# A change to a kernel

A Trainium2 kernel in raw Bass. Each change is traced through the code before it is run; then its result is given, and at the end why.

## The inputs

From the reference program:

~~~python
kernel_name = 'mk_conv_attn_hybrid_d4_conv_nchw512_r4_70652c'
~~~

The reference program's inputs, by name, type and shape:

~~~text
x: float32 [16, 128, 28, 28]
L0_conv_first_factor: float32 [32, 128]
L0_conv_core_tensor: float32 [32, 32, 3, 3]
L0_conv_last_factor: float32 [128, 32]
L0_conv_bias: float32 [128]
L1_conv_w_sieve1: float32 [128, 128]
L1_conv_w_sieve2: float32 [128, 128]
L1_conv_w_source: float32 [128, 128]
L1_conv_w_lin: float32 [128, 128]
L2_attn_Wq: float32 [128, 128]
L2_attn_Wk: float32 [128, 128]
L2_attn_Wv: float32 [128, 128]
L2_attn_Wo: float32 [128, 128]
L2_ffn_Ws: float32 [128, 8]
L2_ffn_bs: float32 [8]
L2_ffn_W1: float32 [8, 128, 512]
L2_ffn_b1: float32 [8, 512]
L2_ffn_W2: float32 [8, 512, 128]
L2_ffn_b2: float32 [8, 128]
L3_attn_w_qkv: float32 [128, 384]
L3_attn_b_qkv: float32 [384]
L3_attn_w_out: float32 [128, 128]
L3_attn_b_out: float32 [128]
L3_ffn_gate_weight: float32 [16, 128]
L3_ffn_w1: float32 [16, 512, 128]
L3_ffn_w2: float32 [16, 128, 512]
~~~

## The kernel

This version passes the check below. Parts that the changes do not touch are left out, as marked.

~~~python
import numpy as np
import concourse.bass as bass
from concourse import mybir
from contextlib import ExitStack
fp32 = mybir.dt.float32
bf16 = mybir.dt.bfloat16
i32 = mybir.dt.int32
ALU = mybir.AluOpType
ACT = mybir.ActivationFunctionType
AX = mybir.AxisListType
P = 128
B = 16
HW = 28
S = HW * HW
# ... lines 15 to 42 left out
def conv_stage(nc, a, R):
    x_v = a["x"].rearrange("b c h w -> c b (h w)")
    KW, RQ = 3, 32
    ROWS = HW // 2
    with ExitStack() as stack:
# ... lines 48 to 103 left out
        def fill(op, h, s_done):
            for g in range(KW):
                lo = max(ROWS * h, g - 1)
                hi = min(ROWS * (h + 1), HW - 1 + g)
                dst = z3[g * RQ:(g + 1) * RQ, lo + 1 - g:hi + 1 - g, 1:HW + 1]
                src = pa[0][g * RQ:(g + 1) * RQ, h, (lo - ROWS * h) * HW:(hi - ROWS * h) * HW]
                ins = op(dst, src.rearrange("p (r w) -> p r w", w=HW))
# ... lines 111 to 119 left out
        with nc.Block() as block:
            @block.sync
            def _(sp):
                for g in range(KW):
                    sp.dma_start(ft3[:, g, :], a["first_t"]).then_inc(s_w, 16)
                for dst, name in ((core, "core_t"), (lastT, "last_t"), (bias, "conv_bias"), (gavg, "gavg"),
                                  (sv1, "sieve1_t"), (sv2, "sieve2_t"), (srcw, "source_t"), (linw, "lin_t")):
                    sp.dma_start(dst[:], a[name]).then_inc(s_w, 16)
                sp.dma_start(R[:, 0, :], x_v[:, 0, :]).then_inc(s_x, 16)
                with sp.Fori(1, B) as i:
                    sp.wait_ge(s_x, 16 * i)
                    sp.dma_start(R[:, bass.ds(i, 1), :], x_v[:, bass.ds(i, 1), :]).then_inc(s_x, 16)
            @block.tensor
            def _(pe):
# ... lines 134 to 142 left out
                def product(w, src, dst):
                    for h in range(2):
                        ins = nc.tensor.matmul(dst[0:w.shape[1], h, 0:HS], w, half(src, h), start=True, stop=True)
# ... lines 146 to 259 left out
PIECES = 3
Q_SLOTS = (0, 0, 1, 1, 0, 2)
K_SLOTS = (0, 1, 0, 1, 2, 0)
D_HEADS, D_DIM = 16, 8
V16 = 4 * (P + D_DIM)
SEG = 256
# ... lines 266 to 277 left out
def attn_inputs(nc, a, R, qd, kd, vd, names, dilated):
    heads, dim = (D_HEADS, D_DIM) if dilated else (A_HEADS, A_DIM)
    chunks = D_CHUNKS if dilated else [(c * P, P) for c in range(S // P)]
    with ExitStack() as stack:
        m = Mem(nc, stack, "qkv_d" if dilated else "qkv")
        two = range(2)
# ... lines 284 to 297 left out
        piece = [[m.sb(f"piece{j}{t}", [P, PIECES, S], bf16) for t in two] for j in two]
# ... lines 299 to 327 left out
        s_stored = [m.sem(f"qkv_stored{j}") for j in two]
        NST = 4 if dilated else 3
        STORED = 16 * NST
# ... lines 331 to 338 left out
        with nc.Block() as block:
            @block.sync
            def _(sp):
                for dst, name in zip([center, var_w, spread] + w, ["center", "var_w", "spread"] + names["w"]):
                    sp.dma_start(dst[:], a[name]).then_inc(s_w, 16)
# ... lines 344 to 349 left out
                for j in two:
                    sp.sem_inc(s_stored[j], STORED)
                with sp.Fori(0, PAIRS) as i:
                    for j in two:
                        img = 2 * i + j
                        for t, dst in enumerate((qd, kd)):
                            sp.wait_ge(s_p3, 4 * i + 4 + 2 * j + t + 1)
                            sp.dma_start(dst[:, :, bass.ds(img, 1), :].rearrange("p c b s -> c p (b s)"),
                                         piece[j][t][:, :, :]).then_inc(s_stored[j], 16)
                        sp.wait_ge(s_vc, 2 * i + 1 + j + 1)
                        if dilated:
                            sp.dma_start(vd[0][bass.ds(img, 1), :, :].rearrange("b k n -> (b k) n"),
                                         v[j][:, :, :, :].rearrange("k c h d -> k (c h d)")).then_inc(s_stored[j], 16)
                            sp.dma_start(vd[1][bass.ds(img, 1), :, :].rearrange("b k n -> (b k) n"),
                                         v16[j][:, :, :].rearrange("k h d -> k (h d)")).then_inc(s_stored[j], 16)
                        else:
                            sp.dma_start(vd[0][bass.ds(img, 1), :, :].rearrange("b k n -> (b k) n"),
                                         v[j][:, :, :, :].rearrange("k c h d -> k (c h d)")).then_inc(s_stored[j], 16)
                for j in two:
                    sp.wait_ge(s_stored[j], STORED * (PAIRS + 1))
            @block.gpsimd
            def _(pool):
# ... lines 372 to 384 left out
                def project(img, i, j, norm_next):
                    for t in two:
                        pool.wait_ge(s_p2, 2 * img + t + 1)
                        nc.gpsimd.tensor_tensor(piece[j][t][:, 2, :], rest[j][t][:], piece[j][t][:, 1, :],
# ... lines 389 to 391 left out
            def _(pe):
                pe.wait_ge(s_w, 16 * WEIGHTS)
                pe.sem_inc(s_v, 1)
                def product(lhs, src, dst):
                    for lo, hi in ((0, BANK), (BANK, S)):
                        ins = nc.tensor.matmul(dst[:, lo:hi], lhs[:], src[:, lo:hi], start=True, stop=True)
# ... lines 398 to 441 left out
            def _(act):
# ... lines 443 to 451 left out
                def project(img, i, j, norm_next):
                    norm_next()
                    act.wait_ge(s_stored[j], STORED * i + STORED)
                    for t in two:
                        act.wait_ge(s_q, 2 * img + t + 1)
                        if dilated:
                            ins = nc.scalar.activation(piece[j][t][:, 0, :], pqk[t][:, 0:S], ACT.Identity, bias=qk_bias[t][:])
                        else:
                            ins = nc.scalar.activation(piece[j][t][:, 0, :], pqk[t][:, 0:S], ACT.Copy)
                        ins.then_inc(s_p1, 1)
                    for t in two:
                        act.wait_ge(s_r, 2 * img + t + 3)
                        nc.scalar.activation(piece[j][t][:, 1, :], rest[j][t][:], ACT.Copy).then_inc(s_p2, 1)
                    if not dilated:
                        act.wait_ge(s_v, img + 2)
                        src = pqk[0][:, 0:full * P].rearrange("k (c h d) -> k c h d", c=full, d=dim)
                        nc.scalar.activation(v[j][:, 0:full, :, 0:dim], src, ACT.Copy).then_inc(s_va, 1)
                run(act, norm, project)
            @block.vector
            def _(dve):
# ... lines 472 to 495 left out
                def project(img, i, j, last):
# ... lines 497 to 499 left out
                    for t in two:
                        dve.wait_ge(s_p1, 2 * img + t + 1)
                        dve.wait_ge(s_p3, 2 * img + t + 1)
                        if dilated:
                            ins = nc.vector.scalar_tensor_tensor(rest[j][t][:], pqk[t][:, 0:S], qk_bias[t][:], piece[j][t][:, 0, :], ALU.add, ALU.subtract)
                        else:
                            ins = nc.vector.tensor_tensor(rest[j][t][:], pqk[t][:, 0:S], piece[j][t][:, 0, :], ALU.subtract)
# ... lines 507 to 509 left out
                    if dilated:
                        dve.wait_ge(s_v, img + 2)
                        dve.wait_ge(s_stored[j], STORED * i + STORED)
# ... lines 513 to 518 left out
                    else:
                        dve.wait_ge(s_va, img + 1)
                        src = pqk[0][:, full * P:(full + 1) * P].rearrange("k (h d) -> k h d", d=dim)
                        nc.vector.tensor_tensor(v[j][:, full, 0:4, 0:dim], src[:, 0:4, :], keep[:, 0:4, :], ALU.mult)
                        nc.vector.tensor_tensor(v[j][:, full, 4:8, 1:], src[:, 4:8, :], keep[:, 4:8, :], ALU.mult).then_inc(s_vc, 1)
# ... lines 524 to 579 left out
def attention(nc, a, R, qd, kd, vd):
# ... lines 581 to 634 left out
    with ExitStack() as stack:
        m = Mem(nc, stack, "attn")
        two = range(2)
# ... lines 638 to 663 left out
        on = m.sb("on", [P, S])
# ... lines 665 to 689 left out
        with nc.Block() as block:
            @block.sync
            def _(sp):
                def load(img, g):
                    for slots, src, dst in ((Q_SLOTS, qd, q), (K_SLOTS, kd, k_)):
                        for r, p in enumerate(slots):
                            s = src[p, 64 * g:64 * g + 64, bass.ds(img.e, 1), :].rearrange("(h d) b s -> d h (b s)", d=A_DIM)
                            sp.dma_start(dst[img.side][g][r * A_DIM:(r + 1) * A_DIM, :, :], s).then_inc(s_ld[img.side][g], 16)
                def load_v(img):
                    sp.dma_start(v[img.side][:, :, :].rearrange("k c n -> k (c n)"),
                                 vd[0][bass.ds(img.e, 1), :, :].rearrange("b k n -> (b k) n")).then_inc(s_vl[img.side], 16)
                load(Turn(0), 0)
                load(Turn(0), 1)
                for dst, name in ((wo, "L2_wo"), (den_c, "L2_den_c"), (den_b, "L2_den_b"), (side_of, "L2_side"), (own, "L2_own"), (ident32, "ident"), (pick32, "L2_pick")):
                    sp.dma_start(dst[:], a[name]).then_inc(s_w, 16)
# ... lines 705 to 870 left out
                        if x == ("turn", 0):
                            nxt.wait(dve, s_mr[0], lambda e: 16 * MROWS * e)
                        if x == ("turn", 1):
                            t.wait(dve, s_mr[1], lambda e: 16 * MROWS * e)
                        if lo is not None:
                            dve.wait_ge(s_fill, pos + 1)
                        if x[0] == "max":
                            g, i = divmod(x[1], GM)
                            into = mx[:, g, i // HEADS4, i % HEADS4:i % HEADS4 + 1] if i < GM - 1 else mxl[:, g:g + 1]
                            nc.vector.tensor_reduce(into, rot[b][:, :, 0:HS], AX.XY, ALU.max).then_inc(s_free, 1)
                        if x[0] == "turn":
                            nc.vector.tensor_copy(mt[x[1]][:, 0:FULL * P], rot[b][0:MROWS * 4, 0, 0:FULL * P // 2].bitcast(bf16))
                            nc.vector.tensor_copy(mt[x[1]][:, FULL * P:S], rot[b][0:MROWS * 4, 1, 0:16]).then_inc(s_free, 1)
                        if x[0] == "compact":
                            nc.vector.reciprocal(rec[:], rot[b][:, 0, 0:BLK]).then_inc(s_free, 1)
                        if x[0] == "den":
                            dve.wait_ge(s_oc, prv.e + 1)
                            nc.vector.tensor_tensor(halves(on[:]), rot[b][:, :, 0:HS], halves(o_both[:]), ALU.mult).then_inc(s_free, 1)
                        if x[0] == "add":
                            r = halves(R[:, prv.e, :])
                            nc.vector.tensor_tensor(r, rot[b][:, :, 0:HS], r, ALU.add).then_inc(s_free, 1)
                pipe.run(dve, do)
OWN = 2 * SEG + 16
def dilated_inputs(nc, a, R, qd, kd, vd):
    with ExitStack() as stack:
        m = Mem(nc, stack, "qkv_d")
        two = range(2)
        w = [m.sb(f"w{n}", [P, 3, P]) for n in range(3)]
        qk_bias = [m.sb(f"qk_bias{t}", [P, 1]) for t in two]
        v_bias = m.sb("v_bias", [P, P])
        eps = m.sb("eps_ln", [P, 1])
        center = m.sb("center", [P, P])
        var_w = m.sb("var_w", [P, 32])
        spread = m.sb("spread", [P, 4, P])
        xc = m.sb("xc", [P, S])
        sq = m.sb("sq", [P, S])
        std = m.sb("std_t", [P, BLK])
        rin = m.sb("rin", [P, BLK])
        xn = [m.sb(f"xn{j}", [P, S]) for j in two]
        rest = [[m.sb(f"rest{j}{t}", [P, OWN]) for t in two] for j in two]
        piece = [[m.sb(f"piece{j}{t}", [P, PIECES, OWN], bf16) for t in two] for j in two]
        v = [m.sb(f"v{j}", [P, 4, D_HEADS, D_DIM + 1]) for j in two]
        v16 = [m.sb(f"v16_{j}", [16, V16]) for j in two]
        pc = m.ps("centred", [P, 2 * BANK])
        pr = m.ps("rstd_rows", [P, 2 * BANK])
        pqk = [m.ps(f"qk{t}", [P, 2 * BANK]) for t in two]
        s_w = m.sem("qkv_weights")
        s_xc = m.sem("centred_ready")
        s_xcc = m.sem("centred_copied")
        s_sq = m.sem("square_ready")
        s_var = m.sem("var_ready")
        s_std = m.sem("std_ready")
        s_rin = m.sem("rstd_ready")
        s_rb = m.sem("rstd_rows_ready")
        s_xn = m.sem("xn_ready")
        s_q = m.sem("qk_ready")
        s_v = m.sem("v_ready")
        s_p1 = m.sem("first_piece_ready")
        s_r = m.sem("rest_ready")
        s_p2 = m.sem("second_piece_ready")
        s_p3 = m.sem("third_piece_ready")
        s_vc = m.sem("v_copied")
# ... lines 933 to 939 stand in the diff
            with eng.Fori(0, PAIRS - 1) as i:
                for j in two:
                    project(2 * i + j, i, j, lambda: norm(2 * i + j + 1, False))
            project(B - 2, PAIRS - 1, 0, lambda: norm(B - 1, False))
            project(B - 1, PAIRS - 1, 1, lambda: None)
        with nc.Block() as block:
            @block.sync
            def _(sp):
                for dst, name in zip([center, var_w, spread] + w, ["center", "var_w", "spread", "L3_wq", "L3_wk", "L3_wv"]):
                    sp.dma_start(dst[:], a[name]).then_inc(s_w, 16)
                for t, name in enumerate(("L3_bq", "L3_bk")):
                    sp.dma_start(qk_bias[t][:], a[name]).then_inc(s_w, 16)
                sp.dma_start(v_bias[:], a["L3_bv"].broadcast_to([P, P])).then_inc(s_w, 16)
                for j in two:
                    sp.sem_inc(s_stored[j], STORED)
                with sp.Fori(0, PAIRS) as i:
                    for j in two:
# ... lines 957 to 964 stand in the diff
                        sp.dma_start(vd[1][bass.ds(img, 1), :, :].rearrange("b k n -> (b k) n"), v16[j][:]).then_inc(s_stored[j], 16)
                for j in two:
                    sp.wait_ge(s_stored[j], STORED * (PAIRS + 1))
            @block.gpsimd
            def _(pool):
                pool.sem_inc(s_p3, 4)
                for j in two:
                    nc.gpsimd.memset(v16[j][:], 0.0)
                    ins = nc.gpsimd.memset(v[j][:, :, :, D_DIM:D_DIM + 1], 1.0)
                ins.then_inc(s_set, 1)
                def project(img, i, j, norm_next):
                    for t in two:
                        pool.wait_ge(s_p2, 2 * img + t + 1)
                        nc.gpsimd.tensor_tensor(piece[j][t][:, 2, :], rest[j][t][:], piece[j][t][:, 1, :],
                                                ALU.subtract).then_inc(s_p3, 1)
                run(pool, lambda n, first: None, project)
            @block.tensor
            def _(pe):
                pe.wait_ge(s_w, 16 * WEIGHTS)
                pe.sem_inc(s_v, 1)
                def centre(src, dst):
                    for lo, hi in ((0, BANK), (BANK, S)):
                        ins = nc.tensor.matmul(dst[:, lo:hi], center[:], src[:, lo:hi], start=True, stop=True)
                    return ins
                def product(lhs, src, dst):
                    nc.tensor.matmul(dst[:, 0:SEG], lhs[:, 0, :], src[:, 0:SEG], start=True, stop=True)
                    for par in two:
                        nc.tensor.matmul(dst[:, SEG:2 * SEG], lhs[:, 1 + par, :], src[:, SEG + SEG * par:2 * SEG + SEG * par], start=(par == 0), stop=(par == 1))
                    return nc.tensor.matmul(dst[:, 2 * SEG:OWN], lhs[:, 0, :], src[:, 3 * SEG:S], start=True, stop=True)
                def norm_steps(n, first):
                    if not first:
                        pe.wait_ge(s_xcc, n)
                    centre(R[:, n, :], pc).then_inc(s_xc, 1)
                    yield
                    pe.wait_ge(s_sq, n + 1)
                    for r in range(4):
                        ins = nc.tensor.matmul(pr[32 * r:32 * r + 32, 0:BLK], var_w[:], sq[:, r * BLK:(r + 1) * BLK], start=True, stop=True)
                    ins.then_inc(s_var, 1)
                    yield
                    pe.wait_ge(s_rin, n + 1)
                    for r, lo, hi in SPREADS:
                        ins = nc.tensor.matmul(pr[:, lo:hi], spread[:, r, :], rin[:, lo - r * BLK:hi - r * BLK], start=True, stop=True)
                    ins.then_inc(s_rb, 1)
                    yield
                def project(img, i, j, norm_next):
                    steps_ = norm_next()
                    step = lambda: next(steps_) if steps_ is not None else None
                    step()
                    pe.wait_ge(s_xn, img + 1)
                    pe.wait_ge(s_vc, img + 1)
                    product(w[0], xn[j], pqk[0]).then_inc(s_q, 1)
                    step()
                    pe.wait_ge(s_r, 2 * img + 2)
                    product(w[1], xn[j], pqk[1]).then_inc(s_q, 1)
                    step()
                    pe.wait_ge(s_r, 2 * img + 3)
                    for c in two:
                        nc.tensor.matmul(pqk[0][:, c * P:(c + 1) * P], xn[j][:, c * P:(c + 1) * P], w[2][:, 0, :], start=True, stop=True)
                    for c in two:
                        for par in two:
                            at = SEG + SEG * par + c * P
                            nc.tensor.matmul(pqk[0][:, (2 + c) * P:(3 + c) * P], xn[j][:, at:at + P], w[2][:, 1 + par, :], start=(par == 0), stop=(par == 1))
# ... lines 1027 to 1035 left out
            def _(act):
# ... lines 1037 to 1044 left out
                def project(img, i, j, norm_next):
                    norm_next()
                    act.wait_ge(s_stored[j], STORED * i + STORED)
                    for t in two:
                        act.wait_ge(s_q, 2 * img + t + 1)
                        nc.scalar.activation(piece[j][t][:, 0, :], pqk[t][:, 0:OWN], ACT.Identity, bias=qk_bias[t][:]).then_inc(s_p1, 1)
                    for t in two:
                        act.wait_ge(s_r, 2 * img + t + 3)
                        nc.scalar.activation(piece[j][t][:, 1, :], rest[j][t][:], ACT.Copy).then_inc(s_p2, 1)
                run(act, norm, project)
            @block.vector
            def _(dve):
# ... lines 1057 to 1075 left out
                def project(img, i, j, last):
# ... lines 1077 to 1079 left out
                    for t in two:
                        dve.wait_ge(s_p1, 2 * img + t + 1)
                        dve.wait_ge(s_p3, 2 * img + t + 1)
                        nc.vector.scalar_tensor_tensor(rest[j][t][:], pqk[t][:, 0:OWN], qk_bias[t][:], piece[j][t][:, 0, :], ALU.add, ALU.subtract).then_inc(s_r, 1)
# ... lines 1084 to 1086 left out
                    dve.wait_ge(s_stored[j], STORED * i + STORED)
                    vb = v_bias[:].rearrange("k (h d) -> k h d", d=D_DIM)
                    src = pqk[0][:, 0:4 * P].rearrange("k (c h d) -> k c h d", c=4, d=D_DIM)
                    for c in range(4):
                        nc.vector.tensor_tensor(v[j][:, c, :, 0:D_DIM], src[:, c], vb, ALU.add)
                    dst = v16[j][:, :].rearrange("k (g x) -> k g x", g=4)[:, :, 0:P].rearrange("k g (j s) -> k g j s", s=32)[:, :, :, 0:D_DIM]
                    nc.vector.tensor_tensor(dst, pqk[0][0:16, 4 * P:5 * P].rearrange("k (g j d) -> k g j d", g=4, d=D_DIM),
                                            v_bias[0:16, :].rearrange("k (g j d) -> k g j d", g=4, d=D_DIM), ALU.add).then_inc(s_vc, 1)
# ... lines 1095 to 1104 left out
def dilated_attention(nc, a, R, qd, kd, vd):
# ... lines 1106 to 1141 left out
    with ExitStack() as stack:
        m = Mem(nc, stack, "dil")
        two = range(2)
# ... lines 1145 to 1148 left out
        side_of = m.sb("side_of", [P, GROUPS])
        ones16 = m.sb("ones16", [P, GROUPS, 32])
        ident = m.sb("ident", [P, P], bf16)
        ident32 = m.sb("ident32", [P, P])
        zeros = m.sb("zeros", [P, 1])
        one = m.sb("one", [P, 1])
        mask_max = m.sb("mask_max", [16, 256])
        mask_exp = m.sb("mask_exp", [16, 256])
        q = [[m.sb(f"q{s}{g}", [D_KR, 8, OWN], bf16) for g in two] for s in two]
        k_ = [[m.sb(f"k{s}{g}", [D_KR, 8, OWN], bf16) for g in two] for s in two]
        v = [m.sb(f"v{s}", [P, 4, D_HEADS * (D_DIM + 1)]) for s in two]
        v16 = [m.sb(f"v16_{s}", [P, V16]) for s in two]
        e_ = m.sb("exps", [P, NP, BANK])
        e16 = m.sb("exps16", [P, 256])
        sm = m.sb("masked_scores", [16, 256])
        sm_max = m.sb("masked_for_max", [16, 256])
        mx = m.sb("mx", [P, D_HEADS, 4])
        mx16 = m.sb("mx16", [16, D_HEADS])
        neg_rest = m.sb("neg_rest", [P, 2, 4, 8])
        neg16 = m.sb("neg16", [16, 2, D_HEADS])
        zero = m.sb("zero", [P, 4, 8])
        mp = [m.sb(f"mp{b}", [P, 4, MROWS, 8], bf16) for b in two]
        mp16 = m.sb("mp16", [P, 2, MROWS, 8], bf16)
        mt = [m.sb(f"mt{b}", [MROWS * 8, OWN], bf16) for b in two]
        o = [m.sb(f"o{gr}", [P, BANK]) for gr in range(GROUPS)]
        o_part = m.sb("o_part", [P, GROUPS, BANK])
        o_sum = [m.sb(f"o_sum{x}", [P, BANK]) for x in two]
        rec = m.sb("rec", [P, P])
        floor16 = m.sb("floor16", [P, 16])
        rec16 = m.sb("rec16", [P, 16])
        on = m.sb("on", [P, BANK])
        on16 = m.sb("on16", [P, 16])
        sbank = [m.ps(f"sbank{b}", [P, BANK]) for b in range(3)]
        acc = m.ps("acc", [P, BANK])
        rot = [m.ps(f"rot{b}", [P, 2, BANK]) for b in two]
        s_w = m.sem("weights")
        s_z = m.sem("zeroed")
        s_ones = m.sem("ones_rows_set")
        s_zp = m.sem("zeroed_by_pool")
        s_set = m.sem("constants_set")
        s_ld = [[m.sem(f"qk_loaded{s}{g}") for g in two] for s in two]
        s_vl = [m.sem(f"v_loaded{s}") for s in two]
        s_mr = [m.sem(f"max_rows_loaded{b}") for b in two]
        s_fill = m.sem("rot_filled")
        s_free = m.sem("rot_free")
        s_sc = m.sem("scores_ready")
        s_ex = m.sem("exps_ready")
        s_e16 = m.sem("exps16_ready")
        s_mx16 = m.sem("mx16_ready")
        s_c16 = m.sem("context16_chain")
        s_on16 = m.sem("context16_normed")
        s_av = m.sem("weighed_groups")
        s_o = m.sem("context_taken")
        s_op = m.sem("context_part_ready")
        s_oc = m.sem("contexts_joined")
        s_mp = m.sem("max_pieces_ready")
        s_ch = m.sem("max_chain")
        LOADS = 16 * 2 * len(Q_SLOTS)
        WEIGHTS = 16 * 9
        with nc.Block() as block:
            @block.sync
            def _(sp):
# ... lines 1211 to 1217 stand in the diff
                                 vd[0][bass.ds(img.e, 1), :, :].rearrange("b k n -> (b k) n")).then_inc(s_vl[img.side], 16)
                    sp.dma_start(v16[img.side][0:16, :], vd[1][bass.ds(img.e, 1), :, :].rearrange("b k n -> (b k) n")).then_inc(s_vl[img.side], 16)
                sp.wait_ge(s_zp, 1)
                sp.wait_ge(s_z, 1)
                load(Turn(0), 0)
                load(Turn(0), 1)
                for dst, name in ((wo, "L3_wo"), (b_out, "L3_bo"), (den_c, "L3_den_c"), (den_b, "L3_den_b"), (side_of, "L3_side"), (ones16, "L3_ones16"),
                                  (ident32, "ident"), (mask_max, "mask_max"), (mask_exp, "mask_exp")):
                    sp.dma_start(dst[:], a[name]).then_inc(s_w, 16)
                load(Turn(1), 0)
                load(Turn(1), 1)
                def do(t):
                    nxt = t.plus(1)
                    if t.lo < 0:
                        load_v(nxt)
                    for (x, pos, b, lo) in pipe.turn(t):
                        if x == ("load", 0) and t.lo < B - 1:
                            t.wait(sp, s_o, lambda e: 4 * e)
                            t.wait(sp, s_on16, lambda e: e)
                            load_v(nxt)
                        if x[0] == "turn":
                            g = x[1]
                            img = nxt if g == 0 else t
                            sp.wait_ge(s_free, pos + 1)
                            for r in range(MROWS):
                                sp.dma_start(q[img.side][g][QROWS + r:QROWS + r + 1, :, :], mt[g][8 * r:8 * r + 8, :]).then_inc(s_mr[g], 16)
                        if x[0] == "load" and t.lo < B - 2:
                            g = x[1]
                            sp.wait_ge(s_ex, D_UN * t.e + D_UN // 2 * (g + 1))
                            sp.wait_ge(s_e16, t.e + 1)
                            load(t.plus(2), g)
                pipe.run(sp, do, peel=2)
            @block.gpsimd
            def _(pool):
                for g in two:
                    nc.gpsimd.memset(k_[1][g][0:QROWS, :, :].bitcast(fp32), 0.0)
                    nc.gpsimd.memset(q[1][g][0:QROWS, :, :].bitcast(fp32), 0.0)
                nc.gpsimd.memset(mp16[:], 0.0)
                nc.gpsimd.memset(zero[:], 0.0).then_inc(s_zp, 1)
                pool.wait_ge(s_zp, 1)
                pool.wait_ge(s_w, WEIGHTS)
                def do(t):
                    n = 6 * (t.e + 1)
                    for (x, pos, b, lo) in pipe.turn(t):
                        im = image_of(t, x)
                        def split(c, src, rest, piece, zero_):
                            ch = Chain(pool, s_ch, 9 * (t.e + 1) + 3 * c, 3)
                            ch.link(nc.gpsimd.tensor_tensor(rest(0), zero_, src, ALU.subtract))
                            ch.link(nc.gpsimd.tensor_tensor(piece(0), rest(0), zero_, ALU.add))
                            ch.link(nc.gpsimd.tensor_tensor(rest(1), rest(0), piece(0), ALU.subtract))
                            ch.done()
                            nc.gpsimd.tensor_tensor(piece(1), rest(1), zero_, ALU.add).then_inc(s_mp, 1)
                            pool.wait_ge(s_mp, n + 2 * c + 1)
                            nc.gpsimd.tensor_tensor(piece(2), rest(1), piece(1), ALU.subtract).then_inc(s_mp, 1)
                        if x[0] == "max" and x[1] in (7, 15):
                            g = x[1] // 8
                            pool.wait_ge(s_free, pos + 1)
                            split(1 + g, mx[:, 8 * g:8 * g + 8, :].rearrange("k h c -> k c h"), lambda r: neg_rest[:, r], lambda p: mp[g][:, :, p, :], zero[:])
                        if x[0] == "max16":
                            pool.wait_ge(s_mx16, t.e + 2)
                            split(0, mx16[:, :].rearrange("k (g h) -> k g h", g=2), lambda r: neg16[:, r, :].rearrange("k (g h) -> k g h", g=2), lambda p: mp16[0:16, :, p, :], zero[0:16, 0:2, :])
# ... lines 1279 to 1292 left out
            def _(pe):
                def do(t):
                    nxt = t.plus(1)
                    for (x, pos, b, lo) in pipe.turn(t):
# ... lines 1297 to 1323 left out
                        if x[0] == "max16":
                            pe.wait_ge(s_ld[nxt.side][1], LOADS * (nxt.half + 1))
                            for h in range(D_HEADS):
                                ins = nc.tensor.matmul(rot[b][0:16, 0, 16 * h:16 * h + 16], q[nxt.side][h // 8][0:QROWS, h % 8, 2 * SEG:OWN],
                                                       k_[nxt.side][h // 8][0:QROWS, h % 8, 2 * SEG:OWN], start=True, stop=True)
# ... lines 1329 to 1338 left out
                        if x[0] == "weigh":
# ... lines 1340 to 1344 left out
                            for seg in two:
                                for kc in two:
                                    for j in range(4):
                                        at = (4 * gr + j) * (D_DIM + 1) - D_DIM * gr
# ... lines 1349 to 1364 left out
                        if x[0] == "score16":
                            pe.wait_ge(s_mr[1], 16 * MROWS * (t.e + 1))
                            for h in range(D_HEADS):
                                ins = nc.tensor.matmul(rot[b][0:16, 0, 16 * h:16 * h + 16], k_[t.side][h // 8][:, h % 8, 2 * SEG:OWN],
                                                       q[t.side][h // 8][:, h % 8, 2 * SEG:OWN], start=True, stop=True)
# ... lines 1370 to 1380 left out
                        if x[0] == "add":
# ... lines 1382 to 1384 left out
                            for bank, at, w, src in parts:
                                ins = nc.tensor.matmul(rot[b][:, bank, at:at + (16 if (bank, at) == (1, SEG) else SEG)], wo[:, w, :], src, start=True, stop=True)
# ... lines 1387 to 1389 left out
            def _(act):
                def do(t):
                    pos16 = None
                    for (x, pos, b, lo) in pipe.turn(t):
                        im = image_of(t, x)
                        if x[0] == "score":
# ... lines 1396 to 1399 left out
                            nc.scalar.activation(e_[:, k % NP, :], sbank[k % 3][:], ACT.Exp, scale=D_DIM ** -0.5).then_inc(s_ex, 1)
                        if x[0] == "score16":
                            pos16 = pos
                        if x[0] == "exp16":
                            act.wait_ge(s_free, pos16 + 1)
                            t.wait(act, s_on16, lambda e: e)
                            nc.scalar.activation(e16[0:16, :], sm[:], ACT.Exp, scale=D_DIM ** -0.5).then_inc(s_e16, 1)
# ... lines 1407 to 1413 left out
                for s in two:
                    for g in two:
                        ins = nc.scalar.activation(k_[s][g][QROWS:D_KR, :, :], zeros[QROWS:D_KR, 0:1].rearrange("p (h s) -> p h s", h=1).broadcast_to([MROWS, 8, OWN]),
# ... lines 1417 to 1420 left out
            def _(dve):
# ... lines 1422 to 1431 left out
                def do(t):
                    nxt, prv = t.plus(1), t.plus(-1)
                    for (x, pos, b, lo) in pipe.turn(t):
# ... lines 1435 to 1444 left out
                        if x[0] == "turn":
                            nc.vector.tensor_copy(mt[x[1]][:, 0:2 * SEG], rot[b][0:MROWS * 8, 0, 0:SEG].bitcast(bf16))
                            nc.vector.tensor_copy(mt[x[1]][:, 2 * SEG:OWN], rot[b][0:MROWS * 8, 1, 0:8].bitcast(bf16)).then_inc(s_free, 1)
# ... lines 1448 to 1462 left out
                        if x[0] == "add":
                            y = rot[b][:, :, :].rearrange("p c n -> p (c n)")
                            for dst, src in checkerboard(R[:, prv.e, :], y):
                                ins = nc.vector.scalar_tensor_tensor(dst, src, b_out[:], dst, ALU.add, ALU.add)
# ... lines 1467 to 1482 left out
def route(nc, a, R, ex, names, xs, table, stage, early, s_early, positions=None, gates=None, counts=None, gates_t=None):
    E, K = ex.n, ex.picks
    with ExitStack() as stack:
        m = Mem(nc, stack, stage)
        two = range(2)
# ... lines 1488 to 1493 left out
        before = m.sb("before", [TOK, P], bf16)
# ... lines 1495 to 1591 left out
        with nc.Block() as block:
            @block.sync
            def _(sp):
                loads = [(center, "center"), (var_w, "var_w"), (spread, "spread"), (router, names["w"]), (ident, "ident"), (before32, "before"), (region, f"region{E}"), (rev, f"rev{E}"),
                         (iota, f"iota{E}")]
                for dst, name in loads:
                    sp.dma_start(dst[:], a[name]).then_inc(s_w, 16)
# ... lines 1599 to 1605 left out
                for dst, src in early:
                    sp.dma_start(dst, src).then_inc(s_early, 16)
# ... lines 1608 to 1613 left out
                for e in range(E):
                    row = sp.value_load(fill[0:1, e:e + 1], min_val=0, max_val=E * REGION - TILE)
                    sp.dma_start(xs[bass.ds(row, TILE), :], zrow[:]).then_inc(s_zero, 16)
                sp.wait_ge(s_zero, 16 * (ex.spare + E))
            @block.gpsimd
            def _(pool):
                pool.wait_ge(s_set, 1)
                pool.sem_inc(s_hold, 1)
                with pool.Fori(0, PAIRS) as i:
                    for j in two:
# ... lines 1624 to 1627 left out
                        for k in range(K):
                            for c in range(NCH):
                                pool.indirect_dma_start(xs, bass.IndirectOffsetOnAxis(ap=posi[j][:, k, c:c + 1], axis=0),
# ... lines 1631 to 1634 left out
            def _(pe):
                pe.wait_ge(s_w, 16 * WEIGHTS)
                pe.wait_ge(s_set, 1)
                def product(lhs, src, dst):
                    for lo, hi in ((0, BANK), (BANK, S)):
                        ins = nc.tensor.matmul(dst[:, lo:hi], lhs[:], src[:, lo:hi], start=True, stop=True)
# ... lines 1641 to 1721 left out
            def _(dve):
# ... lines 1723 to 1744 left out
                def assign(img, j, last):
                    ch = Chain(dve, s_ch, LINKS * img, LINKS)
                    def first_max(src, mx_, out):
                        ch.link(nc.vector.tensor_reduce(mx_, src, AX.X, ALU.max))
                        ch.link(nc.vector.tensor_tensor(eq[:], src, over(mx_), ALU.is_equal))
# ... lines 1750 to 1862 left out
def first_tiles(sp, ex, table, xs, x, s_x):
    for t in range(AHEAD):
        row = sp.value_load(table[0:1, 0, t:t + 1], min_val=0, max_val=ex.rows - TILE)
        sp.dma_start(x[t][:], xs[bass.ds(row, TILE), :]).then_inc(s_x[t], 16)
def move_tiles(sp, ex, t, table, xs, x, s_x, s_px):
# ... lines 1868 to 1872 left out
    row = sp.value_load(table[0:1, 0, bass.ds(t.t + AHEAD, 1)], min_val=0, max_val=ex.rows - TILE)
    sp.dma_start(x[q][:], xs[bass.ds(row, TILE), :]).then_inc(s_x[q], 16)
def experts_gelu(nc, a, xs, ys, table, w1, w2, s_early):
# ... lines 1876 to 1878 left out
    with ExitStack() as stack:
        m = Mem(nc, stack, "gelu")
        two = range(2)
        bl = [m.sb("b1_lanes", [P, E * FF // P]), m.sb("b2_lanes", [P, E])]
        br = [m.sb("b1_rest", [P, 2, E * FF // P]), m.sb("b2_rest", [P, 2, E])]
        bp = [m.sb("b1_lane_pieces", [P, PIECES, E * FF // P], bf16), m.sb("b2_lane_pieces", [P, PIECES, E], bf16)]
        b1 = m.sb("b1_pieces", [PIECES, E * FF], bf16)
        b2 = m.sb("b2_pieces", [PIECES, E * P], bf16)
        ones = m.sb("ones", [PIECES, TILE], bf16)
# ... lines 1888 to 1896 left out
        py = [m.ps(f"py{n}", [P, BANK]) for n in two]
# ... lines 1898 to 1912 left out
        with nc.Block() as block:
            @block.sync
            def _(sp):
# ... lines 1916 to 1919 left out
                for p in range(PIECES):
                    sp.dma_start(b1[p:p + 1, :].rearrange("o (k n) -> o k n", k=P), bp[0][:, p, :]).then_inc(s_b, 16)
                    sp.dma_start(b2[p:p + 1, :].rearrange("o (k n) -> o k n", k=P), bp[1][:, p, :]).then_inc(s_b, 16)
                def tile(t):
                    move_tiles(sp, ex, t, table, xs, x, s_x, s_px)
                    if t.lo >= 2:
                        sp.wait_ge(s_y, t.t - 1)
                        sp.dma_start(ys[bass.ds(t.t * TILE - 2 * TILE, TILE), :], y[t.lo % 2][:]).then_inc(s_st[t.lo % 2], 16)
# ... lines 1928 to 1932 left out
            def _(pe):
                pe.wait_ge(s_w, 16)
                pe.wait_ge(s_early, 16 * 2 * E)
                pe.wait_ge(s_b, 16 * 2 * PIECES)
# ... lines 1937 to 1943 left out
                def tile(t_):
# ... lines 1945 to 1947 left out
                    if lo < NT:
                        e = pe.value_load(table[0:1, 1, bass.ds(t, 1)], min_val=0, max_val=E - 1)
                        if lo >= 2:
                            pe.wait_ge(s_h, t - 1)
                        nc.tensor.matmul(ph[n][:, :], ones[:], b1[:, bass.ds(e * FF, FF)], start=True, stop=False)
                        pe.wait_ge(s_xT, t + 1)
                        nc.tensor.matmul(ph[n][:, :], xT[n][:], w1[:, bass.ds(e, 1), :].rearrange("p o f -> p (o f)"), start=False, stop=True).then_inc(s_ph, 1)
# ... lines 1955 to 1961 left out
                    if lo >= 2:
                        e = pe.value_load(table[0:1, 1, bass.ds(t - 2, 1)], min_val=0, max_val=E - 1)
                        if lo >= 4:
                            pe.wait_ge(s_y, t - 3)
                        nc.tensor.matmul(py[n][:, 0:P], ones[:], b2[:, bass.ds(e * P, P)], start=True, stop=False)
                        pe.wait_ge(s_hT, t - 1)
                        for c in range(4):
                            ins = nc.tensor.matmul(py[n][:, 0:P], hT[n][:, c, :], w2[:, bass.ds(e, 1), c, :].rearrange("p o d -> p (o d)"), start=False, stop=(c == 3))
# ... lines 1970 to 2016 left out
def combine(nc, a, R, ys, positions, gates):
    with ExitStack() as stack:
        m = Mem(nc, stack, "combine")
        two = range(2)
# ... lines 2021 to 2035 left out
        with nc.Block() as block:
# ... lines 2037 to 2040 left out
            def _(pool):
# ... lines 2042 to 2044 left out
                with pool.Fori(0, PAIRS) as i:
                    for j in two:
# ... lines 2047 to 2051 left out
                        for c in range(NCH):
                            pool.indirect_dma_start(yg[j][:, c, :], None, ys, bass.IndirectOffsetOnAxis(ap=idx[j][:, c:c + 1], axis=0)).then_inc(s_g[j], 16)
# ... lines 2054 to 2079 left out
def experts_silu(nc, a, xs, table, counts, ymean, w1, s_early):
# ... lines 2081 to 2083 left out
    with ExitStack() as stack:
        m = Mem(nc, stack, "silu")
        two = range(2)
# ... lines 2087 to 2116 left out
        with nc.Block() as block:
# ... lines 2118 to 2129 left out
            def _(pe):
# ... lines 2131 to 2139 left out
                def tile(t_):
                    t, lo, n = t_.t, t_.lo, t_.lo % 2
                    turn(t + 1, lo + 1, t_.fours + (1 if lo % NX < NX - 1 else 2))
                    if lo < NT:
                        e = pe.value_load(table[0:1, 1, bass.ds(t, 1)], min_val=0, max_val=E - 1)
# ... lines 2145 to 2147 left out
                        nc.tensor.matmul(ph[n][:, :], xT[n][:], w1[:, bass.ds(e, 1), :].rearrange("p o f -> p (o f)"), start=True, stop=True).then_inc(s_ph, 1)
# ... lines 2149 to 2172 left out
            def _(dve):
                nc.vector.memset(acc[:], 0.0)
                nc.vector.memset(onesc[:], 1.0).then_inc(s_z, 1)
                dve.wait_ge(s_z, 1)
                def copy_x(t, lo):
                    if lo < NT:
                        dve.wait_ge(s_px, t + 1)
                        if lo >= 2:
                            dve.wait_ge(s_ph, t - 1)
                        nc.vector.tensor_copy(xT[lo % 2][:], px[lo % 2][:, 0:TILE]).then_inc(s_xT, 1)
                def tile(t_):
                    t, lo, n = t_.t, t_.lo, t_.lo % 2
                    copy_x(t + 1, lo + 1)
                    if 1 <= lo <= NT:
                        e = dve.value_load(table[0:1, 1, bass.ds(t - 1, 1)], min_val=0, max_val=E - 1)
                        dve.wait_ge(s_h, t)
                        if lo >= 2:
                            dve.wait_ge(s_acc, t - 1)
                        part = acc[:, bass.ds(e, 1), :].rearrange("p o f -> p (o f)")
                        nc.vector.tensor_tensor(part, h[1 - n][:], part, ALU.add).then_inc(s_acc, 1)
                copy_x(0, 0)
                run_tiles(dve, NT, tile)
                dve.wait_ge(s_w, 32)
                ch = Chain(dve, s_ch, 0, 4)
                ch.link(nc.vector.tensor_scalar(cnt[:], counts[:], 1.0, None, ALU.max))
                ch.link(nc.vector.reciprocal(rcnt[:], cnt[:]))
                ch.link(nc.vector.tensor_tensor(scaled[:], only[:], rcnt[:, :].rearrange("p (o e) -> p o e", o=1).broadcast_to([P, E, E]), ALU.mult))
                dve.wait_ge(s_sum, 1)
                ch.link(nc.vector.tensor_copy(sums[:, :, :].rearrange("p e c -> p (e c)"), psum_[:, 0:4 * E]))
                for c in range(4):
                    ins = nc.vector.tensor_tensor(mean[:, :, c, :], scaled[:], sums[:, :, c:c + 1].broadcast_to([P, E, E]), ALU.mult)
                ins.then_inc(s_mean, 1)
                dve.wait_ge(s_y, 1)
                nc.vector.tensor_copy(ymean[:], pm[0:E, 0:P]).then_inc(s_z, 1)
                dve.wait_ge(s_z, 2)
def finish(nc, R, gates_t, ymean, out):
    out_v = out.rearrange("b c h w -> c b (h w)")
    with ExitStack() as stack:
        m = Mem(nc, stack, "finish")
        pa = [m.ps(f"pa{j}", [P, 2, BANK]) for j in range(4)]
        s_p = m.sem("product_ready")
        s_add = m.sem("added")
        s_out = m.sem("result_stored")
        with nc.Block() as block:
            @block.tensor
            def _(pe):
                with pe.Fori(0, B // 4) as i:
                    for j in range(4):
                        pe.wait_ge(s_add, 4 * i + j + 1)
                        for h in range(2):
                            ins = nc.tensor.matmul(pa[j][:, h, 0:HS], ymean[:], gates_t[:, 4 * i + j, h * HS:(h + 1) * HS], start=True, stop=True)
                        ins.then_inc(s_p, 1)
            @block.vector
            def _(dve):
                dve.sem_inc(s_add, 4)
                with dve.Fori(0, B // 4) as i:
                    for j in range(4):
                        dve.wait_ge(s_p, 4 * i + j + 1)
                        r = R[:, 4 * i + j, :].rearrange("p (h n) -> p h n", h=2)
                        nc.vector.tensor_tensor(r, pa[j][:, :, 0:HS], r, ALU.add).then_inc(s_add, 1)
            @block.sync
            def _(sp):
                with sp.Fori(0, PAIRS) as i:
                    sp.wait_ge(s_add, 2 * i + 6)
# ... lines 2237 to 2244 stand in the diff
    dilated_attention(nc, a, R, qd, kd, (vd, v16))
def routed_gelu(nc, a, R):
    xs = nc.dram_tensor("gelu_rows", (GELU.rows, P), fp32, kind="Internal").ap()
    ys = nc.dram_tensor("gelu_out_rows", (GELU.tiles * TILE, P), fp32, kind="Internal").ap()
    with ExitStack() as stack:
        m = Mem(nc, stack, "gelu_route")
        table = m.sb("table", [1, 2, GELU.tiles], i32)
        positions = m.sb("positions", [TOK, B, NCH], i32)
        gates = m.sb("gates", [TOK, B, NCH])
        w1 = m.sb("w1", [P, GELU.n, FF])
        w2 = m.sb("w2", [P, GELU.n, 4, P])
        s_early = m.sem("expert_weights")
        early = [(w1[:, e, :], a["L2_w1"][e]) for e in range(GELU.n)]
        early += [(w2[:, e, :, :], a["L2_w2"][e].rearrange("(c f) d -> f c d", c=4)) for e in range(GELU.n)]
        route(nc, a, R, GELU, dict(w="L2_router", b="L2_router_b"), xs, table, "r1", early, s_early, positions=positions, gates=gates)
        experts_gelu(nc, a, xs, ys, table, w1, w2, s_early)
        combine(nc, a, R, ys, positions, gates)
def routed_silu(nc, a, R, out):
    xs = nc.dram_tensor("silu_rows", (SILU.rows, P), fp32, kind="Internal").ap()
    with ExitStack() as stack:
        m = Mem(nc, stack, "silu_route")
        table = m.sb("table", [1, 2, SILU.tiles], i32)
        counts = m.sb("counts", [P, SILU.n])
        gates_t = m.sb("gates_t", [SILU.n, B, S])
        ymean = m.sb("ymean", [SILU.n, P])
        w1 = m.sb("w1", [P, SILU.n, FF])
        s_early = m.sem("expert_weights")
        early = [(w1[:, e, :], a["L3_w1"][e]) for e in range(SILU.n)]
        route(nc, a, R, SILU, dict(w="L3_router"), xs, table, "r2", early, s_early, counts=counts, gates_t=gates_t)
        experts_silu(nc, a, xs, table, counts, ymean, w1, s_early)
        finish(nc, R, gates_t, ymean, out)
def program(nc, a, out):
    with ExitStack() as stack:
        m = Mem(nc, stack, "main")
        R = m.sb("resid", [P, B, S])
        conv_stage(nc, a, R)
        qd = nc.dram_tensor("q_pieces", (PIECES, P, B, S), bf16, kind="Internal").ap()
        kd = nc.dram_tensor("k_pieces", (PIECES, P, B, S), bf16, kind="Internal").ap()
        v1 = nc.dram_tensor("v_rows", (B, P, (S // P + 1) * A_HEADS * (A_DIM + 1)), fp32, kind="Internal").ap()
        attn_inputs(nc, a, R, qd, kd, (v1,), dict(w=["L2_wq", "L2_wk", "L2_wv"]), False)
        attention(nc, a, R, qd, kd, (v1,))
        routed_gelu(nc, a, R)
        dilated_layer(nc, a, R)
        routed_silu(nc, a, R, out)
def layouts(v):
    d = {}
    d["x"] = v["x"]
    d["first_t"] = v["L0_conv_first_factor"].T
    d["core_t"] = v["L0_conv_core_tensor"].transpose(0, 3, 2, 1).reshape(32, 3, 96)
    d["last_t"] = v["L0_conv_last_factor"].T
    d["conv_bias"] = v["L0_conv_bias"].reshape(P, 1)
    d["sieve1_t"] = v["L1_conv_w_sieve1"].T
    d["sieve2_t"] = v["L1_conv_w_sieve2"].T
    d["source_t"] = v["L1_conv_w_source"].T
    d["lin_t"] = v["L1_conv_w_lin"].T
    k = np.arange(P)
    d["gavg"] = ((k[:, None] // 4 == k[None, :] // 4) * 0.25).astype(np.float32)
    d["center"] = (np.eye(P) - 1.0 / P).astype(np.float32)
    d["var_w"] = np.full((P, 32), 1.0 / P, np.float32)
    d["spread"] = np.broadcast_to(k[:, None, None] == 32 * np.arange(4)[None, :, None], (P, 4, P)).astype(np.float32)
    d["ident"] = np.eye(P, dtype=np.float32)
# ... lines 2306 to 2317 left out
    odd = k // D_DIM % 2 == 1
# ... lines 2319 to 2322 left out
    wo = v["L3_attn_w_out"].reshape(4, 4, D_DIM, P).transpose(1, 0, 2, 3).reshape(P, P)
# ... lines 2324 to 2326 left out
    mine = k % 32 // D_DIM
    d["L3_side"] = (mine[:, None] == np.arange(4)[None, :]).astype(np.float32)
    d["L3_ones16"] = np.broadcast_to(((k < 16)[:, None, None]) & (np.arange(32)[None, None, :] // D_DIM == np.arange(4)[None, :, None]), (P, 4, 32)).astype(np.float32)
# ... lines 2330 to 2334 left out
    kind = np.zeros(16, int)
    kind[curve] = np.arange(16) % 4
    head = np.arange(D_HEADS) % 4
    mine = kind[:, None] == head[None, :]
# ... lines 2339 to 2358 left out
def kernel(**inputs):
# ... lines 2360 to 2363 left out
    a = {n: nc.dram_tensor(n + "_in", x.shape, mybir.dt.from_np(x.dtype), kind="ExternalInput").ap() for n, x in arrays.items()}
    out = nc.dram_tensor("result", (B, P, HW, HW), fp32, kind="ExternalOutput").ap()
# ... lines 2366 to 2368 left out
~~~

## The check

Each version is built for the chip and then run in the instruction-level simulator with its race detector on. The run must end, and the outputs must be finite and agree with the reference within bounds. A version can fail by a data race, a semaphore race, a deadlock, NaN or inf, wrong values, a read of memory that it has not written, or a refusal by the build. The simulator fills memory that was never written with NaN and refuses most reads of bytes that still belong to an earlier tile. The race detector takes semaphore waits and drains, with what follows from them, as order. Queue order serves between TensorE's matmuls and transposes, except in the row-tile case below; on another engine it does not order a compute instruction's write after an earlier compute instruction's read, whatever the distance. It also counts as data races, when nothing orders them, two engines on one PSUM bank and 32-partition quadrant, reads included; two matmuls from different row tiles of one tiling mode into one bank and quadrant; and two Pool instructions in which different Q7 cores both read or both write the same 16 partitions, the cores being counted from each operand's start partition. A wait on an engine's compute instruction covers its earlier compute instructions. Most reads of SBUF or PSUM bytes last written under another tensor's name are refused, padding included.

## Change 1, to the kernel above

~~~diff
--- before.py
+++ after.py
@@ -933,7 +933,7 @@
         s_set = m.sem("qkv_constants_set")
         s_pad = m.sem("v_padding_set")
         s_stored = [m.sem(f"qkv_stored{j}") for j in two]
-        STORED = 16 * 4
+        STORED = 16 * 14
         WEIGHTS = 9
         def run(eng, norm, project):
             norm(0, True)
@@ -957,8 +957,10 @@
                         img = 2 * i + j
                         for t, dst in enumerate((qd, kd)):
                             sp.wait_ge(s_p3, 4 * i + 4 + 2 * j + t + 1)
-                            sp.dma_start(dst[:, :, bass.ds(img, 1), :].rearrange("p c b s -> c p (b s)"),
-                                         piece[j][t][:, :, :]).then_inc(s_stored[j], 16)
+                            for g in two:
+                                for p in range(PIECES):
+                                    sp.dma_start(dst[p, g, :, bass.ds(img, 1), :, :].rearrange("d b h s -> (b h) d s"),
+                                                 piece[j][t][64 * g:64 * g + 64, p, :]).then_inc(s_stored[j], 16)
                         sp.wait_ge(s_vc, 2 * i + 1 + j + 1)
                         sp.dma_start(vd[0][bass.ds(img, 1), :, :].rearrange("b k n -> (b k) n"),
                                      v[j][:, :, :, :].rearrange("k c h d -> k (c h d)")).then_inc(s_stored[j], 16)
@@ -1211,7 +1213,7 @@
                 def load(img, g):
                     for slots, src, dst in ((Q_SLOTS, qd, q), (K_SLOTS, kd, k_)):
                         for r, p in enumerate(slots):
-                            s = src[p, 64 * g:64 * g + 64, bass.ds(img.e, 1), :].rearrange("(h d) b s -> d h (b s)", d=D_DIM)
+                            s = src[p, g, :, bass.ds(img.e, 1), :, :].rearrange("d b h s -> d (b h) s")
                             sp.dma_start(dst[img.side][g][r * D_DIM:(r + 1) * D_DIM, :, :], s).then_inc(s_ld[img.side][g], 16)
                 def load_v(img):
                     sp.dma_start(v[img.side][:, :, :].rearrange("k c n -> k (c n)"),
@@ -2237,8 +2239,8 @@
                     sp.dma_start(out_v[:, bass.ds(2 * i, 2), :], R[:, bass.ds(2 * i, 2), :]).then_inc(s_out, 16)
                 sp.wait_ge(s_out, 16 * PAIRS)
 def dilated_layer(nc, a, R):
-    qd = nc.dram_tensor("dil_q_pieces", (PIECES, P, B, OWN), bf16, kind="Internal").ap()
-    kd = nc.dram_tensor("dil_k_pieces", (PIECES, P, B, OWN), bf16, kind="Internal").ap()
+    qd = nc.dram_tensor("dil_q_pieces", (PIECES, 2, D_DIM, B, 8, OWN), bf16, kind="Internal").ap()
+    kd = nc.dram_tensor("dil_k_pieces", (PIECES, 2, D_DIM, B, 8, OWN), bf16, kind="Internal").ap()
     vd = nc.dram_tensor("dil_v_rows", (B, P, 4 * D_HEADS * (D_DIM + 1)), fp32, kind="Internal").ap()
     v16 = nc.dram_tensor("dil_v16_rows", (B, 16, V16), fp32, kind="Internal").ap()
     dilated_inputs(nc, a, R, qd, kd, (vd, v16))
~~~

### Trace

1. The hunks, in order.
 - `STORED = 16 * 14` in `dilated_inputs`: the constant for `s_stored[j]`, used by the opening `sem_inc`, by the waits of ScalarE and VectorE, and by sync's final wait.
 - The q/k store: one DMA per (j, t) becomes six, over g in 0..1 and p in 0..2, with a 64-partition SBUF source and a rearranged DRAM destination.
 - `load` in `dilated_attention`: the DRAM source view changes; the destination and semaphore do not.
 - `dilated_layer`: `qd` and `kd` go from (3, 128, 16, OWN) to (3, 2, 8, 16, 8, OWN), with OWN = 2*256+16 = 528.

2. Does 14 match the number of DMAs that raise `s_stored[j]`? Per image on side j, t runs over 2, g over 2 and p over 3, giving 12. Then come the store to `vd[0]` from `v[j]` and the store to `vd[1]` from `v16[j]`, giving 14. Each increments by 16, so an image adds 224 = STORED. Formerly it was 2 + 2 = 4, matching `16 * 4`. The count agrees.

3. The waits by hand. `sp.sem_inc(s_stored[j], STORED)` puts 224 in first.
 - i = 0: ScalarE waits `STORED * i + STORED` = 224, met by the opening increment alone.
 - i = 1: it waits 448, met only when all 14 DMAs of pair 0 on side j are complete.
 - i = 4: it waits 1120 = 224 + 4*224.
 - i = 7: it waits 1792.
 - The final `sp.wait_ge(s_stored[j], STORED * (PAIRS + 1))` asks 2016 with PAIRS = 8, and the total is 224 + 8*224 = 2016.
 No wait exceeds the total that arrives.

4. Could increments from a later pair fill an earlier wait? The Trainium skill's page on DMA warns that two DMAs in flight sharing one semaphore can let a partial threshold pass. Here each threshold is the sum of the opening increment and everything issued for the earlier pairs. For pair i, the q/k stores follow `sp.wait_ge(s_p3, 4 * i + 4 + 2 * j + t + 1)`. That count comes from GpSimd after `s_p2`, which comes from ScalarE after its own wait on `s_stored[j]`. So pair i's q/k stores cannot be issued before that threshold was reached. The v stores follow `s_vc`, raised by VectorE after `dve.wait_ge(s_stored[j], STORED * i + STORED)`, which therefore has been met as well. ScalarE's wait is itself upstream of VectorE's work through `s_p1`. No later increment can stand in for a missing earlier one.

5. Are the six stores ordered after the writers of `piece[j][t]`? The single wait on `s_p3` precedes all six. With i = 0, j = 0, t = 0 it asks 5: the opening 4 plus GpSimd's first third piece. That instruction waited on `s_p2` for piece 1, which ScalarE wrote after piece 0, and it reads piece 1. The wait therefore covers all three p slots, and the 64-partition slices at 0 and 64 together name every partition. For i = 7, j = 1, t = 1 it asks 28+4+2+1+1 = 36 = 4 + 32, the last third piece. Reuse of `piece[j][t]` by ScalarE is held by step 3's wait on all 14. GpSimd's rewrite follows ScalarE's through `s_p2`. Nothing is left unordered here.

6. The destination view. `dst[p, g, :, bass.ds(img, 1), :, :]` leaves dims d = 8, b = 1, h = 8, s = 528 with steps 16*8*528 = 67584, 4224, 528, 1. Then `"d b h s -> (b h) d s"` merges b and h: the b step 4224 equals 8*528, so the merge is regular, giving h step 528 count 8. The view is (8, 8, 528) with steps 528, 67584, 1.
 The source `piece[j][t][64 * g:64 * g + 64, p, :]` is (64, 528). Row-major flattening pairs source partition 8*h + d with view element (h, d). Both sides hold 33792 elements.

7. Is a DMA whose two sides have different shapes accepted? (8, 8, 528) faces (64, 528). Printed passing lines have unequal ranks: `b1[p:p + 1, :].rearrange("o (k n) -> o k n", k=P)` is (1, 128, n) against `bp[0][:, p, :]` of (128, n), and `q[...][QROWS + r:QROWS + r + 1, :, :]` is (1, 8, 528) against `mt[g][8 * r:8 * r + 8, :]` of (8, 528). Strict equality of shape is thus not demanded, though both differ only by a dim of size one. The Trainium skill does not say whether a split of 64 into 8 by 8 is refused. Its page on DMA describes descriptors as contiguous runs with each side's slowest dim considered separately, k dividing both (8 and 64 give k = 8), and the semaphore still reaching 16. That treats the two sides as streams of equal size. The doubt stays small but open.

8. SBUF-side rule: the DMA takes partitions from dim 0 only. The SBUF side is untouched by any regrouping: dim 0 is 64 partitions, the next is 528 contiguous bf16. The partition-stepping trap in later dims, which splitting 64 on the SBUF side would risk, does not arise as written, since the split stands on the DRAM side.

9. Does `load` read back the same mapping? `src[p, g, :, bass.ds(img.e, 1), :, :].rearrange("d b h s -> d (b h) s")` is (8, 8, 528), element (d, h, s). The destination `dst[...][r * D_DIM:(r + 1) * D_DIM, :, :]` is 8 partitions by (8, 528), the same shape. Example: p = 1, g = 1, h = 3, d = 5. The store took partition 64 + 29 = 93. The old load took channel 64*g + (h d) = 64 + 8*3 + 5 = 93 to destination partition r*8 + 5, head slot 3. The values agree. Had the store been d-major, heads and dims would have been swapped; the order `(b h) d s` settles it.

10. Is every DRAM byte read also written under its name? The size is 3*2*8*16*8*528 elements, equal to 3*128*16*528. Images 0..15 are all stored, each with both g, all p, d and h. `Q_SLOTS` and `K_SLOTS` name p in 0..2 only. Sync's final wait at 2016 ends the stage before `dilated_attention` issues its first `load`. Reads are neither early nor of unwritten bytes.

11. Descriptors and registers. Each store has 64 runs of 1056 bytes, eight per engine, far under 65,535. The loop body has 24 q/k stores with a register offset; `load` in the same program already has 24 such DMAs for two groups of one image. Step 67584 is on the DRAM side; the printed `dst[:, :, bass.ds(img, 1), :]` view in `attn_inputs` already steps 128*16*784 there. `s_ld` counts are unchanged: LOADS = 192 for 12 loads per group.

12. Other users of `qd` and `kd`: only `load` names them in the printed lines of `dilated_attention`. Lines 1106 to 1141 are left out. `attn_inputs` and `attention` use their own tensors from `program`, with the old layout on both ends.

13. Weighing. Counts, waits, layout on write and read, and coverage all close. The riskiest new access is the 64-partition store into an 8 by 8 by 528 view: its order is closed by `"d b h s -> (b h) d s"`, and the leftover doubt is a refusal by the builder over unequal shapes, which the printed unequal-rank DMAs make unlikely. The forecast is a pass.

Verdict before the run: it passes the check (chance of passing: 86 in 100).

### Result

The version passed the check. It also gave the right result on a Trainium2 chip.

## Why change 1 passed

A near version failed with a semaphore race:

~~~text
SemaphoreRace: Activation (I-18772) waits for semaphore $118 qkv_d_qkv_stored0 >= 128, which can be met by SP (I-11179) (incremented it to 80), SP (I-11184) (incremented it to 96), SP (I-11189) (incremented it to 112), SP (I-11194) (incremented it to 128) and also by SP (I-11212) (incremented it to 240), SP (I-11213) (incremented it to 256), SP (I-11221) (incremented it to 272), SP (I-11226) (incremented it to 288): on hardware the wait may pass after either.
~~~

From that version to this one:

~~~diff
--- before.py
+++ after.py
@@ -934,5 +934,5 @@
         s_pad = m.sem("v_padding_set")
         s_stored = [m.sem(f"qkv_stored{j}") for j in two]
-        STORED = 16 * 4
+        STORED = 16 * 14
         WEIGHTS = 9
         def run(eng, norm, project):
~~~

The riskiest place is the completion count. Splitting each q/k store by `for g in two` and `for p in range(PIECES)` makes 2*2*3 = 12 DMAs per image on side j; the `vd[0]` and `vd[1]` stores make 14, each raising `s_stored[j]` by 16. `STORED = 16 * 14` = 224 equals that sum, so `act.wait_ge(s_stored[j], STORED * i + STORED)` asks 448 at i = 1, which needs all 14 stores of pair 0, and no store of pair 1 can issue before it passes.

The near version kept `STORED = 16 * 4`. Its wait at i = 1 asks 128 while the opening `sem_inc` gives 64, so four of the fourteen completions meet it. The message shows this: SP increments to 80, 96, 112 and 128 meet `>= 128`, but so do others, to 240, 256, 272 and 288. ScalarE could then likely rewrite `piece[0][t]` while stores still read it (the message names only the semaphore).

The rule is in the message, and the skill's DMA page agrees: with DMAs in flight on one semaphore, only the full sum says that all landed. The layout holds because the store's `"d b h s -> (b h) d s"` and the load's `"d b h s -> d (b h) s"` name the same DRAM element for each (d, h, s).

The trace in hindsight. Steps 2 to 4 decided it: 12 + 2 = 14 stores, 224 per image, 2016 = 224 + 8*224 at the end, and each threshold the opening increment plus the full sum of the earlier pairs' stores, with no later store issued before ScalarE's wait for that sum.

Step 11 says "`load` in the same program already has 24 such DMAs for two groups of one image"; one `load` call issues 2 * 6 = 12, so two groups do make 24, and the store side's "24 q/k stores" is per body of two images: 12 each. Both numbers stand recounted.

Step 7 left open whether (8, 8, 528) against (64, 528) is accepted; the run settles that the build takes it and the values are right, on the chip too. Step 12 rested partly on left-out lines.

To carry over. When one DMA is split into several that raise the same semaphore, recount the increments per trip and check that the constant in the opening increment and in every wait equals that sum; a smaller threshold can be met by a subset of the completions.
